# A change to a kernel

A Trainium2 kernel in raw Bass. Each change is traced through the code before it is run; then its result is given, and at the end why.

## The inputs

From the reference program:

~~~python
kernel_name = 'mk_recurrent_d1_jaxref_r8_2b962f'
~~~

The reference program's inputs, by name, type and shape:

~~~text
L0_attn_x: float32 [16, 256, 128]
L0_attn_wq: float32 [32, 4, 4]
L0_attn_wk: float32 [32, 4, 4]
L0_attn_wv: float32 [32, 4, 4]
L0_attn_wi: float32 [4, 384]
L0_attn_bi: float32 [4]
L0_attn_wf: float32 [4, 384]
L0_attn_bf: float32 [4]
L0_attn_ln_w: float32 [128]
L0_ffn_router_w: float32 [128, 8]
L0_ffn_router_b: float32 [8]
L0_ffn_w1: float32 [8, 128, 1024]
L0_ffn_b1: float32 [8, 1024]
L0_ffn_w2: float32 [8, 512, 128]
L0_ffn_b2: float32 [8, 128]
~~~

## The kernel

This version passes the check below. Parts that the changes do not touch are left out, as marked.

~~~python
from contextlib import ExitStack
import concourse.bass as bass
from concourse import mybir
F32 = mybir.dt.float32
F32R = mybir.dt.float32r
BF16 = mybir.dt.bfloat16
I32 = mybir.dt.int32
ALU = mybir.AluOpType
ACT = mybir.ActivationFunctionType
AX = mybir.AxisListType
P = 128
def mlstm_moe_block(nc, x, wq, wk, wv, wi, bi, wf, bf, ln_w, router_w, router_b, w1, b1, w2, b2, out):
    B, S, D = x.shape
    NTOK = B * S
    T = NTOK // P
    NH = bi.shape[0]
    DH = D // NH
    DA = DH + 1
    E = w1.shape[0]
    H2 = w1.shape[2]
    HID = H2 // 2
    HC = HID // P
    R = B * NH
    NBLK = T + E - 1
    NX = 4
    CH = 3
    assert NBLK % CH == 0 and S == 2 * P and D == P and R == 64
    NCH = NBLK // CH
    XG = 4
# ... lines 30 to 39 stand in the diff
    BIG = 3.0e38
    xs_dram = nc.dram_tensor("xs_sorted", (NBLK * P, D), F32).ap()
    ys_dram = nc.dram_tensor("ys_sorted", (NBLK * P, D), F32).ap()
    x_t = x.rearrange("b (k p) d -> p (b k) d", p=P)
    out_t = out.rearrange("b (k p) d -> p (b k) d", p=P)
    ctx = ExitStack()
    with ctx:
        def sb(name, shape, dt=F32):
            return ctx.enter_context(nc.sbuf_tensor(name, shape, dt))
        def sem(name):
            return ctx.enter_context(nc.semaphore(name))
        x_sb = sb("x_sb", [P, T, D])
        xn = sb("xn", [P, T, D])
        yg = xn
        xnT = sb("xnT", [P, NTOK])
        u_all = sb("u_all", [P, T, NH, DA])
        w1_sb = sb("w1_sb", [P, E * H2])
# ... lines 57 to 63 left out
        zeros = sb("zeros", [P, S])
# ... lines 65 to 69 left out
        blk_start = sb("blk_start", [P, NBLK])
        row_i = sb("row_i", [P, 1], I32)
        row_m = sb("row_m", [P, 1], I32)
        row_e = sb("row_e", [P, 1])
        nat = sb("nat", [P, 3, 4])
# ... lines 75 to 78 left out
        gates_raw = sb("gates_raw", [2 * NH, 3 * D])
        gates_w = sb("gates_w", [2 * NH, D])
        gate_cols = sb("gate_cols", [P, GW + P])
        gate_bias = sb("gate_bias", [1, 2 * R])
        rw_sb = sb("rw_sb", [P, E])
        rb_sb = sb("rb_sb", [P, E])
        gamma = sb("gamma", [P, D])
        b_parts = sb("b_parts", [P, H2 + D], BF16)
        stats = sb("stats", [P, T, 6])
        mv = sb("mv", [P, T, 2])
        NR = 64
        veps = sb("veps", [P, NR])
# ... lines 91 to 94 left out
        rstd = sb("rstd", [P, T])
        nmr = sb("nmr", [P, T])
# ... lines 97 to 99 left out
        oh = sb("oh", [P, E, T], BF16)
        cnt = sb("cnt", [P, E, T])
        csum = sb("csum", [P, E, T])
        pos3 = sb("pos3", [P, E, T])
        ecount = sb("ecount", [P, E])
        ecount_i = sb("ecount_i", [P, E], I32)
        epad_i = sb("epad_i", [P, E], I32)
        epad = sb("epad", [P, E])
        eend = sb("eend", [P, E])
        edelta = sb("edelta", [P, E])
        posf = sb("posf", [P, T])
        pos = sb("pos", [P, T], I32)
        bcmp = sb("bcmp", [P, NBLK, E])
        bexp = sb("bexp", [P, NBLK])
        bexp_i = sb("bexp_i", [P, NBLK], I32)
        bhot = sb("bhot", [P, NBLK], BF16)
        bhot_x = sb("bhot_x", [P, NBLK, P], BF16)
        ig = sb("ig", [R, S])
        fg = sb("fg", [R, S])
        ga = sb("ga", [R, S])
        gb = sb("gb", [R, S])
        gc = sb("gc", [R, S])
        lf = sb("lf", [R, S])
        fsum = sb("fsum", [R, S])
        gg = sb("gg", [R, S])
        mm = sb("mm", [R, S])
        nm = sb("nm", [R, S])
        nm2 = sb("nm2", [P, S], F32R)
        eo_row = sb("eo_row", [R, P])
        w_row = sb("w_row", [R, P])
        fl_row = sb("fl_row", [R, S])
        tm = sb("tm", [P, 6, R])
# ... lines 132 to 141 left out
        sq = cm[:, 1, :, :, :].rearrange("p k h s -> p (k h s)").rearrange("p (t h d) -> p t h d", t=GT, h=NH)
        ssum = sb("ssum", [P, GT * NH])
        den = sb("den", [P, GT * NH])
        rden = sb("rden", [P, GT * NH])
        coef = sb("coef", [P, GT * NH])
        xsT = sb("xsT", [P, 2, P])
# ... lines 148 to 160 stand in the diff
        s_w2 = sem("s_w2")
        s_chain = sem("s_chain")
        s_nat = sem("s_nat")
        s_wT = sem("s_wT")
        s_wbd = sem("s_wbd")
        s_gw = sem("s_gw")
        s_xn = sem("s_xn")
        s_xT = sem("s_xT")
        s_xTe = sem("s_xTe")
        s_lg = sem("s_lg")
        s_gp = sem("s_gp")
        s_oh = sem("s_oh")
        s_cnt = sem("s_cnt")
        s_pos = sem("s_pos")
        s_scat = sem("s_scat")
        s_bexp = sem("s_bexp")
        s_bhot = sem("s_bhot")
        s_abs = sem("s_abs")
        s_u = sem("s_u")
        s_w = sem("s_w")
        s_ln = sem("s_ln")
        s_mm = sem("s_mm")
        s_rows = sem("s_rows")
# ... lines 184 to 192 left out
        s_dm = sem("s_dm")
# ... lines 194 to 199 left out
        s_oe = sem("s_oe")
# ... lines 201 to 212 left out
        s_yg = [sem(f"s_yg{i}") for i in range(NG)]
        s_norm = sem("s_norm")
        s_yt = sem("s_yt")
        s_fin = sem("s_fin")
        s_out = sem("s_out")
        NSMALL = 12
        block = ctx.enter_context(nc.Block())
        @block.sync
# ... lines 221 to 246 stand in the diff
                             ys_sb[:, c % 2, :, :]).then_inc(s_yst[c % 2], 16)
            sp.wait_ge(s_scat, 16 * T)
            for c in range(NCH):
                if c >= NX:
                    sp.wait_ge(s_xsp, (c - NX + 1) * CH)
                sp.dma_start(xs_sb[:, c % NX, :, :],
                             xs_dram[c * CH * P:(c + 1) * CH * P, :].rearrange("(n p) d -> p n d", p=P)).then_inc(s_xs[c % NX], 16)
                if c >= NX - 1:
# ... lines 255 to 263 stand in the diff
            pool.memset(zeros[:, :], 0.0).then_inc(s_zero, 1)
            pool.memset(ident[:, :], 0.0).then_inc(s_const, 1)
            pool.memset(block4[:, :], 1.0).then_inc(s_const, 1)
# ... lines 267 to 273 left out
            pool.affine_select(out=b4, in_=b4, compare_op=ALU.is_ge, fill=0.0,
                               base=0, pattern=[[-4, P // 4], [0, 4]], channel_multiplier=1).then_inc(s_const, 1)
            pool.affine_select(out=head_mask[:, :, :], in_=head_mask[:, :, :], compare_op=ALU.is_ge, fill=0.0,
                               base=0, pattern=[[-DH, NH], [0, DA]], channel_multiplier=1).then_inc(s_const, 1)
            pool.affine_select(out=pick_f[:, :], in_=pick_f[:, :], compare_op=ALU.not_equal, fill=1.0,
                               base=0, pattern=[[-1, R]], channel_multiplier=1).then_inc(s_const, 1)
# ... lines 280 to 284 left out
            pool.affine_select(out=head_mask[:, :, :], in_=head_mask[:, :, :], compare_op=ALU.is_ge, fill=0.0,
                               base=DH - 1, pattern=[[DH, NH], [0, DA]], channel_multiplier=-1).then_inc(s_const, 1)
            pool.affine_select(out=pick_f[:, :], in_=pick_f[:, :], compare_op=ALU.not_equal, fill=1.0,
                               base=-R, pattern=[[-1, R]], channel_multiplier=1).then_inc(s_const, 1)
# ... lines 289 to 291 left out
                      allow_small_or_imprecise_dtypes=True).then_inc(s_const, 1)
            pool.iota(blk_start[:, :], [[P, NBLK]], base=0, channel_multiplier=0,
                      allow_small_or_imprecise_dtypes=True).then_inc(s_const, 1)
# ... lines 295 to 305 stand in the diff
                if b >= 2:
                    pool.wait_ge(s_stp, b - 1)
                pool.tensor_tensor(vw[:, b % 2, :, :], va[:, b % 2, 0, :, :],
                                   tm[:, 3, NH * b:NH * (b + 1)].unsqueeze(2).to_broadcast([P, NH, DA]),
                                   ALU.mult).then_inc(s_vw, 1)
                for k in range(2):
                    pool.wait_ge(s_dm, 2 * b + k + 1)
                    d = dm[:, b % 2, k, :, :]
                    pool.affine_select(out=d, in_=d, compare_op=ALU.is_ge, fill=0.0, base=0,
# ... lines 315 to 344 stand in the diff
                    act.wait_ge(s_o, b - 1)
                act.activation(kT[:, b % 2, :], bank[0][:, S:2 * S], ACT.Copy)
                for h in range(NH):
                    hs = slice(h * DH, (h + 1) * DH)
                    act.activation(qm[hs, b % 2, h, :], bank[0][hs, 0:S], ACT.Copy)
                act.activation(q1[:, b % 2, :], bank[0][:, P:S], ACT.Copy).then_inc(s_qke, 1)
            def decay(b):
# ... lines 352 to 355 left out
                for k in range(2):
                    for h in range(NH):
                        src = bank[2 + h // 2][:, (h % 2) * S + k * P:(h % 2) * S + (k + 1) * P]
# ... lines 359 to 373 stand in the diff
                    act.wait_ge(s_uu, j - 1)
                act.activation(th[:, j % 2, :], bank[2 * (j % 2) + 1][:, :], ACT.Tanh, scale=0.5).then_inc(s_th, 1)
            def prodT(j):
# ... lines 377 to 379 left out
                act.activation(uT[:, j % 2, :, :], bank[5][:, :], ACT.Copy, scale=0.5).then_inc(s_ute, 1)
            for j in range(NBLK + 1):
                if j < NBLK:
# ... lines 383 to 392 stand in the diff
            def link(ins):
                chain[0] += 1
                ins.then_inc(s_chain, 1)
                dve.wait_ge(s_chain, chain[0])
            def rsqrt(v, n):
                a, b, y, y2 = ra[:, 0:n], rb_[:, 0:n], ry[:, 0:n], ry2[:, 0:n]
                link(dve.tensor_scalar(a.bitcast(I32), v.bitcast(I32), 1, None, ALU.logical_shift_right))
                link(dve.tensor_scalar(y.bitcast(I32), a.bitcast(I32), -1.0, float(0x5F3759DF), ALU.mult, ALU.add))
                for _ in range(3):
                    link(dve.tensor_tensor(a, y, y, ALU.mult))
                    link(dve.scalar_tensor_tensor(b, a, -0.5, v, ALU.mult, ALU.mult))
                    link(dve.scalar_tensor_tensor(y2, b, 1.5, y, ALU.add, ALU.mult))
                    y, y2 = y2, y
                return y
            for g in range(LG):
                for t in range(g * TL, (g + 1) * TL):
                    if t % TG == 0:
                        dve.wait_ge(s_x[t // TG], 16)
                    last = dve.bn_stats(stats[:, t, :], x_sb[:, t, :])
                link(last)
                for t in range(g * TL, (g + 1) * TL):
                    last = dve.bn_aggr(mv[:, t, :], stats[:, t, :])
                link(last)
                gs = slice(g * TL, (g + 1) * TL)
# ... lines 417 to 424 stand in the diff
                    dve.wait_ge(s_small, 16 * NSMALL)
                    dve.wait_ge(s_const, 18)
                    for n in range(3):
                        dve.tensor_tensor(natbd[:, n, :].rearrange("p (g i) -> p g i", i=4),
                                          block4[:, :].rearrange("p (g i) -> p g i", i=4),
                                          nat[:, n, :].unsqueeze(1).to_broadcast([P, P // 4, 4]),
                                          ALU.mult).then_inc(s_nat, 1)
                    link(dve.tensor_tensor(gates_w[:, :], gates_raw[:, 0:D], gates_raw[:, D:2 * D], ALU.add))
                    dve.tensor_tensor(gates_raw[:, 0:D], gates_w[:, :], gates_raw[:, 2 * D:3 * D], ALU.add).then_inc(s_nat, 1)
                    dve.memset(gate_cols[:, :], 0.0).then_inc(s_chain, 1)
                    chain[0] += 1
                    dve.tensor_copy(pick[:, :], pick_f[:, :]).then_inc(s_nat, 1)
                    dve.tensor_scalar(gamma[:, :], gamma[:, :], 1.0, None, ALU.add).then_inc(s_chain, 1)
# ... lines 438 to 440 left out
                    dve.wait_ge(s_chain, chain[0])
                    dve.tensor_copy(row_e[:, :], row_m[:, :]).then_inc(s_chain, 1)
# ... lines 443 to 463 stand in the diff
            link(dve.tensor_reduce(rmax[:, :], lg[:, :, :], AX.X, ALU.max))
            link(dve.tensor_tensor(r1[:, :, :], lg[:, :, :], rmax[:, :].unsqueeze(2).to_broadcast([P, T, E]), ALU.is_equal))
            link(dve.tensor_tensor(lg[:, :, :], r1[:, :, :], desc8[:, :].unsqueeze(1).to_broadcast([P, T, E]), ALU.mult))
# ... lines 467 to 515 stand in the diff
            dve.wait_ge(s_tmp, 1)
# ... lines 517 to 522 stand in the diff
                    dve.wait_ge(s_o, b - 1)
                    dve.wait_ge(s_vw, b - 1)
                dve.tensor_copy(va[:, b % 2, :, :, 0:DH],
                                bank[1][:, :].rearrange("p (k h d) -> p k h d", k=2, d=DH)[:, :, 0:NH, :]).then_inc(s_ve, 1)
                dve.tensor_copy(kt[:, b % 2, :], bank[1][:, P:2 * P]).then_inc(s_ve2, 1)
            def scores(b):
                for k in range(2):
# ... lines 530 to 533 left out
                    dve.tensor_tensor(cm[:, b % 2, k, :, :], dm[:, b % 2, k, :, :],
                                      bank[4 + k][:, :].rearrange("p (h s) -> p h s", h=NH), ALU.mult).then_inc(s_cm, 1)
            def state(b):
# ... lines 537 to 539 left out
                dve.tensor_tensor(st[:, b % 2, :, :], head_mask[:, :, :],
                                  bank[6][:, 0:NH * DA].rearrange("p (h d) -> p h d", h=NH), ALU.mult).then_inc(s_st, 1)
            def outputs(b):
                dve.wait_ge(s_o, b + 1)
                hd = "p (h d) -> p h d"
                n = NH * DA
                dve.tensor_copy(u_all[:, 2 * b, :, :], bank[7][:, 0:n].rearrange(hd, h=NH))
                link(dve.tensor_tensor(ot[:, :, :], bank[7][:, 2 * n:3 * n].rearrange(hd, h=NH),
                                       tm[:, 2, NH * b:NH * (b + 1)].unsqueeze(2).to_broadcast([P, NH, DA]), ALU.mult))
                dve.tensor_tensor(u_all[:, 2 * b + 1, :, :], ot[:, :, :], bank[7][:, n:2 * n].rearrange(hd, h=NH),
                                  ALU.add).then_inc(s_oe, 1)
            def attention(b0, b1_):
                evac_v(b0)
                for b in range(b0, b1_):
                    state(b)
                    scores(b)
# ... lines 556 to 587 stand in the diff
                if j >= 2:
                    dve.wait_ge(s_h, j - 1)
                dve.tensor_copy(xsT[:, j % 2, :], bank[4][:, 0:P]).then_inc(s_xse, 1)
            def product(j):
# ... lines 592 to 594 left out
                dve.scalar_tensor_tensor(uu[:, j % 2, :], th[:, j % 2, :], 1.0, bank[2 * (j % 2)][:, :],
                                         ALU.add, ALU.mult).then_inc(s_uu, 1)
            def evac_y(j):
                dve.wait_ge(s_yp, j + 1)
# ... lines 599 to 605 stand in the diff
                    evac_xs(j + 1)
                if j < NBLK:
# ... lines 608 to 630 stand in the diff
                    last = pe.transpose(bank[q % 2][:, i * P:(i + 1) * P], xn[:, 4 * q + i, :], ident[:, :])
                last.then_inc(s_xT, 1)
            def logits(q):
                pe.wait_ge(s_xTe, q + 1)
                for t in range(4 * q, 4 * q + 4):
                    last = pe.matmul(bank[2][:, t * E:(t + 1) * E], xnT[:, t * P:(t + 1) * P], rw_sb[:, :],
# ... lines 637 to 639 left out
            def gates(b):
                pe.matmul(bank[6][:, 0:S], gate_cols[:, GW - NH * b:GW - NH * b + P], xnT[:, b * S:(b + 1) * S],
                          start=(b == 0), stop=False)
            pe.wait_ge(s_const, 18)
            for q in range(T // 4):
                transposes(q)
                if q == 0:
                    pe.wait_ge(s_nat, 5)
                    for n in range(3):
                        pe.transpose(bank[4][:, n * P:(n + 1) * P], natbd[:, n, :], ident[:, :])
# ... lines 650 to 665 stand in the diff
                last = pe.transpose(bank[7][:, n * R:(n + 1) * R], v, idr)
            last.then_inc(s_tmp, 1)
            def project(b):
                xb = xnT[:, b * S:(b + 1) * S]
                if b >= 1:
                    pe.wait_ge(s_qke, b)
                pe.matmul(bank[0][:, 0:S], wbd[:, 0, :], xb, start=True, stop=True)
                pe.matmul(bank[0][:, S:2 * S], wvk[:, 1, :], xb, start=True, stop=True).then_inc(s_qkp, 1)
# ... lines 674 to 677 left out
                pe.matmul(bank[1][:, 2 * P:3 * P], xnT[:, b * S + P:(b + 1) * S], wvk[:, 0, :], start=True, stop=True).then_inc(s_vp, 1)
# ... lines 679 to 685 left out
            def attention(b0, b1_):
                project(b0)
                for b in range(b0, b1_):
                    pe.wait_ge(s_qke, b + 1)
                    if b >= 1:
                        pe.wait_ge(s_cm, 2 * b)
                    for k in range(2):
                        pe.matmul(bank[4 + k][:, :], kT[:, b % 2, k * P:(k + 1) * P],
                                  qm[:, b % 2, :, k * P:(k + 1) * P], start=True, stop=True).then_inc(s_sc, 1)
                    pe.wait_ge(s_vw, b + 1)
                    pe.wait_ge(s_ve2, b + 1)
                    if b >= 1:
                        pe.wait_ge(s_st, b)
                    pe.matmul(bank[6][:, 0:NH * DA], kt[:, b % 2, :],
                              vw[:, b % 2, :, :].rearrange("p h d -> p (h d)"), start=True, stop=True).then_inc(s_stp, 1)
                    if b + 1 < b1_:
                        project(b + 1)
                    if b >= 1:
                        pe.wait_ge(s_oe, b)
                    n = NH * DA
                    for k in range(2):
                        pe.wait_ge(s_cm, 2 * b + k + 1)
                        for h in range(NH):
                            pe.matmul(bank[7][:, k * n + h * DA:k * n + (h + 1) * DA], cm[:, b % 2, k, h, :],
                                      va[:, b % 2, k, h, :], start=True, stop=True)
                    pe.wait_ge(s_st, b + 1)
                    pe.matmul(bank[7][:, 2 * n:3 * n], q1[:, b % 2, :],
                              st[:, b % 2, :, :].rearrange("p h d -> p (h d)"), start=True, stop=True).then_inc(s_o, 1)
# ... lines 714 to 737 left out
            def down(j, e2):
# ... lines 739 to 741 left out
                yb = bank[6][:, 0:D]
                pe.matmul(yb, bhot_x[:, j, :], b_parts[:, H2:H2 + D], start=True, stop=False)
                for c in range(HC):
                    last = pe.matmul(yb, uT[:, j % 2, c, :], w2_sb[:, bass.ds(e2 + c * D, D)],
                                     start=False, stop=(c == HC - 1))
# ... lines 747 to 752 stand in the diff
            for j in range(NBLK + 2):
                if j + 1 < NBLK:
                    rowsT(j + 1)
                if j < NBLK:
                    e = pe.value_load(bexp_i[0:1, j:j + 1], min_val=0, max_val=E - 1)
                    hidden(j, e * H2)
                if 1 <= j <= NBLK:
                    productT(j - 1)
                if j >= 2:
                    e = pe.value_load(bexp_i[0:1, j - 2:j - 1], min_val=0, max_val=E - 1)
# ... lines 763 to 782 left out
~~~

## The check

Each version is built for the chip and then run in the instruction-level simulator with its race detector on. The run must end, and the outputs must be finite and agree with the reference within bounds. A version can fail by a data race, a semaphore race, a deadlock, NaN or inf, wrong values, a read of memory that it has not written, or a refusal by the build. The simulator fills memory that was never written with NaN and refuses most reads of bytes that still belong to an earlier tile.

## Change 1, to the kernel above

~~~diff
--- before.py
+++ after.py
@@ -30,10 +30,10 @@
     TG = T // XG
     LG = 2
     TL = T // LG
-    BA = 8
-    BG = 4
-    NG = B // BG
-    GT = 2 * BG
+    BA = 9
+    GROUPS = [(0, 4), (4, 4), (8, 4), (12, 2), (14, 2)]
+    NG = len(GROUPS)
+    GT = 8
     EPS_LN = 1e-5
     EPS_N = 1e-8
     GW = R - NH
@@ -148,13 +148,17 @@
         th = dm[:, 0, :, :, :].rearrange("p k h s -> p k (h s)")
         uT = dm[:, 1, :, :, :]
         uu = cm[:, 0, :, :, :].rearrange("p k h s -> p k (h s)")
-        yt = w1_sb[:, 0:T * D].rearrange("p (g t d) -> p g t d", g=NG, d=D)
+        yt = w1_sb[:, 0:T * D].rearrange("p (t d) -> p t d", d=D)
         b_f = dm[0:E, :, :, :, :].rearrange("p a k h s -> p (a k h s)")[:, 0:H2 + D]
         b_r = cm[0:E, :, :, :, :].rearrange("p a k h s -> p (a k h s)")[:, 0:H2 + D]
         bank = [ctx.enter_context(nc.psum_tensor(f"bank{i}", [P, 512], F32)) for i in range(8)]
         s_x = [sem(f"s_x{i}") for i in range(XG)]
         s_small = sem("s_small")
         s_const = sem("s_const")
+        s_bp = sem("s_bp")
+        s_xna = sem("s_xna")
+        s_rs = sem("s_rs")
+        s_ig = sem("s_ig")
         s_zero = sem("s_zero")
         s_fill = sem("s_fill")
         s_w1 = sem("s_w1")
@@ -221,26 +225,13 @@
         def _(sp):
             for i in range(XG):
                 sp.dma_start(x_sb[:, i * TG:(i + 1) * TG, :], x_t[:, i * TG:(i + 1) * TG, :]).then_inc(s_x[i], 16)
-                if i == 0:
-                    for n, w in enumerate((wq, wk, wv)):
-                        sp.dma_start(nat[:, n, :], w.rearrange("h o i -> (h o) i")).then_inc(s_small, 16)
-                    sp.dma_start(rw_sb[:, :], router_w).then_inc(s_small, 16)
-                    sp.dma_start(rb_sb[:, :], router_b.partition_broadcast(P)).then_inc(s_small, 16)
-                    sp.dma_start(gates_raw[0:NH, :], wi).then_inc(s_small, 16)
-                    sp.dma_start(gates_raw[NH:2 * NH, :], wf).then_inc(s_small, 16)
-                    for n, v in enumerate((bi, bf)):
-                        sp.dma_start(gate_bias[0:1, n * R:(n + 1) * R].rearrange("p (b h) -> p b h", h=NH),
-                                     v.partition_broadcast(B).unsqueeze(0)).then_inc(s_small, 16)
-                    sp.dma_start(gamma[:, :], ln_w.partition_broadcast(P)).then_inc(s_small, 16)
-                    sp.dma_start(b_f[:, 0:H2], b1).then_inc(s_small, 16)
-                    sp.dma_start(b_f[:, H2:H2 + D], b2).then_inc(s_small, 16)
-            sp.wait_ge(s_zero, 1)
-            sp.dma_start(xs_dram.rearrange("(n p) d -> p n d", p=P),
-                         zeros[:, 0:D].unsqueeze(1).to_broadcast([P, NBLK, D])).then_inc(s_fill, 16)
             for e in range(E):
                 sp.dma_start(w1_sb[:, e * H2:(e + 1) * H2], w1[e]).then_inc(s_w1, 16)
             sp.dma_start(w2_sb[:, :].rearrange("p (e c d) -> p e c d", e=E, c=HC),
                          w2.rearrange("e (c p) d -> p e c d", p=P)).then_inc(s_w2, 16)
+            sp.wait_ge(s_zero, 1)
+            sp.dma_start(xs_dram.rearrange("(n p) d -> p n d", p=P),
+                         zeros[:, 0:D].unsqueeze(1).to_broadcast([P, NBLK, D])).then_inc(s_fill, 16)
             def store(c):
                 sp.wait_ge(s_ye, CH * (c + 1))
                 sp.dma_start(ys_dram[c * CH * P:(c + 1) * CH * P, :].rearrange("(n p) d -> p n d", p=P),
@@ -255,9 +246,10 @@
                     store(c - NX + 1)
             for c in range(NCH - NX + 1, NCH):
                 store(c)
-            for g in range(NG):
+            for g, (b0, nb) in enumerate(GROUPS):
+                ts = slice(2 * b0, 2 * (b0 + nb))
                 sp.wait_ge(s_fin, g + 1)
-                sp.dma_start(out_t[:, g * GT:(g + 1) * GT, :], yt[:, g, :, :]).then_inc(s_out, 16)
+                sp.dma_start(out_t[:, ts, :], yt[:, ts, :]).then_inc(s_out, 16)
             sp.wait_ge(s_out, 16 * NG)
         @block.gpsimd
         def _(pool):
@@ -295,11 +287,21 @@
             pool.iota(row_i[:, :], [[0, 1]], base=0, channel_multiplier=1).then_inc(s_const, 1)
             pool.memset(va[:, :, :, :, DH:DA], 1.0).then_inc(s_ones, 1)
             pool.memset(qm[:, :, :, :], 0.0).then_inc(s_ones, 1)
-            pool.wait_ge(s_fill, 16)
-            pool.wait_ge(s_pos, 1)
-            for t in range(T):
-                pool.indirect_dma_start(xs_dram, bass.IndirectOffsetOnAxis(ap=pos[:, t:t + 1], axis=0),
-                                        xn[:, t, :], None).then_inc(s_scat, 16)
+            pool.wait_ge(s_small, 16 * NSMALL)
+            pool.memset(b_parts[:, :], 0.0).then_inc(s_bp, 1)
+            pool.wait_ge(s_bp, 1)
+            pool.tensor_copy(b_parts[0:E, :], b_f).then_inc(s_bp, 1)
+            pool.wait_ge(s_bp, 2)
+            pool.tensor_tensor(b_r, b_f, b_parts[0:E, :], ALU.subtract).then_inc(s_bp, 1)
+            pool.wait_ge(s_bp, 3)
+            pool.tensor_copy(b_parts[32:32 + E, :], b_r).then_inc(s_bp, 1)
+            pool.wait_ge(s_bp, 4)
+            pool.tensor_copy(b_f, b_parts[32:32 + E, :]).then_inc(s_bp, 1)
+            pool.wait_ge(s_bp, 5)
+            pool.tensor_tensor(b_r, b_r, b_f, ALU.subtract).then_inc(s_bp, 1)
+            pool.wait_ge(s_bp, 6)
+            pool.tensor_copy(b_parts[64:64 + E, :], b_r).then_inc(s_bp, 1)
+            pool.wait_ge(s_bp, 7)
             def batch_masks(b):
                 pool.wait_ge(s_ve, b + 1)
                 pool.wait_ge(s_tm, 1)
@@ -315,30 +317,61 @@
                                        pattern=[[0, NH], [1, P]], channel_multiplier=-1).then_inc(s_dsel, 1)
             for b in range(BA):
                 batch_masks(b)
+                if b == 0:
+                    pool.wait_ge(s_fill, 16)
+                    pool.wait_ge(s_pos, 1)
+                else:
+                    for t in range((b - 1) * T // (BA - 1), b * T // (BA - 1)):
+                        pool.indirect_dma_start(xs_dram, bass.IndirectOffsetOnAxis(ap=pos[:, t:t + 1], axis=0),
+                                                xn[:, t, :], None).then_inc(s_scat, 16)
+            batch_masks(BA)
             pool.wait_ge(s_yst[0], 16 * ((NCH + 1) // 2))
             pool.wait_ge(s_yst[1], 16 * (NCH // 2))
-            per = T // (B - BA)
             for b in range(BA, B):
-                for t in range((b - BA) * per, (b - BA + 1) * per):
+                for t in range((b - BA) * T // (B - BA), (b - BA + 1) * T // (B - BA)):
+                    g = [2 * b0 <= t < 2 * (b0 + nb) for b0, nb in GROUPS].index(True)
                     pool.indirect_dma_start(yg[:, t, :], None, ys_dram,
                                             bass.IndirectOffsetOnAxis(ap=pos[:, t:t + 1], axis=0))\
-                        .then_inc(s_yg[t // GT], 16)
-                batch_masks(b)
+                        .then_inc(s_yg[g], 16)
+                if b + 1 < B:
+                    batch_masks(b + 1)
         @block.scalar
         def _(act):
-            for q in range(T // 4):
-                act.wait_ge(s_xT, q + 1)
-                act.activation(xnT[:, q * 512:(q + 1) * 512], bank[q % 2][:, :], ACT.Copy).then_inc(s_xTe, 1)
+            for n, w in enumerate((wq, wk, wv)):
+                act.dma_start(nat[:, n, :], w.rearrange("h o i -> (h o) i")).then_inc(s_small, 16)
+            act.dma_start(rw_sb[:, :], router_w).then_inc(s_small, 16)
+            act.dma_start(gates_raw[0:NH, :], wi).then_inc(s_small, 16)
+            act.dma_start(gates_raw[NH:2 * NH, :], wf).then_inc(s_small, 16)
+            for n, v in enumerate((bf, bi)):
+                act.dma_start(gate_bias[0:1, n * R:(n + 1) * R].rearrange("p (b h) -> p b h", h=NH),
+                              v.partition_broadcast(B).unsqueeze(0)).then_inc(s_small, 16)
+            act.dma_start(rb_sb[:, :], router_b.partition_broadcast(P)).then_inc(s_small, 16)
+            act.dma_start(gamma[:, :], ln_w.partition_broadcast(P)).then_inc(s_small, 16)
+            act.dma_start(b_f[:, 0:H2], b1).then_inc(s_small, 16)
+            act.dma_start(b_f[:, H2:H2 + D], b2).then_inc(s_small, 16)
+            for g in range(LG):
+                act.wait_ge(s_rs, g + 1)
+                for t in range(g * TL + 1, (g + 1) * TL, 2):
+                    act.activation(xn[:, t, :], x_sb[:, t, :], ACT.Identity, scale=rstd[:, t:t + 1],
+                                   bias=nmr[:, t:t + 1]).then_inc(s_xna, 1)
+                    if t % 4 == 3 and t // 4 >= 1:
+                        q = t // 4 - 1
+                        act.wait_ge(s_xT, q + 1)
+                        act.activation(xnT[:, q * 512:(q + 1) * 512], bank[q % 2][:, :], ACT.Copy).then_inc(s_xTe, 1)
+            q = T // 4 - 1
+            act.wait_ge(s_xT, q + 1)
+            act.activation(xnT[:, q * 512:(q + 1) * 512], bank[q % 2][:, :], ACT.Copy).then_inc(s_xTe, 1)
+            act.wait_ge(s_gp, 1)
+            act.activation(ga[:, :], bank[6][0:R, 0:S], ACT.Abs).then_inc(s_abs, 1)
             act.wait_ge(s_abs, 1)
             act.activation(gb[:, :], ga[:, :], ACT.Exp, scale=-1.0).then_inc(s_u, 1)
+            act.activation(ig[:, :], bank[6][R:2 * R, 0:S], ACT.Copy).then_inc(s_ig, 1)
             act.wait_ge(s_w, 1)
             act.activation(lf[:, :], gc[:, :], ACT.Ln).then_inc(s_ln, 1)
-            act.wait_ge(s_mm, 1)
+            act.wait_ge(s_mm, 2)
+            act.activation(w_row[:, :], gg[:, 0:P], ACT.Exp, bias=nm[:, P - 1:P]).then_inc(s_rows, 1)
             act.activation(eo_row[:, :], mm[:, P:S], ACT.Exp, scale=-1.0, bias=mm[:, P - 1:P]).then_inc(s_rows, 1)
-            act.activation(w_row[:, :], gg[:, 0:P], ACT.Exp, bias=nm[:, P - 1:P]).then_inc(s_rows, 1)
             act.activation(fl_row[:, :], ga[:, :], ACT.Exp, scale=-1.0).then_inc(s_rows, 1)
-            act.wait_ge(s_bhot, 1)
-            act.activation(bhot_x[:, :, :], bhot[:, :].unsqueeze(2).to_broadcast([P, NBLK, P]), ACT.Copy).then_inc(s_bexp, 1)
             def evac_qk(b):
                 act.wait_ge(s_qkp, b + 1)
                 if b >= 2:
@@ -359,15 +392,20 @@
                         last = act.activation(dm[:, b % 2, k, h, :], src, ACT.Exp,
                                               bias=tm[:, k, NH * b + h:NH * b + h + 1])
                     last.then_inc(s_dm, 1)
-            def attention(b0, b1_):
+            def attention(b0, b1_, finish={}):
                 evac_qk(b0)
                 decay(b0)
                 for b in range(b0, b1_):
                     if b + 1 < b1_:
                         evac_qk(b + 1)
                         decay(b + 1)
+                    if b in finish:
+                        tanh_y(finish[b])
             act.wait_ge(s_ones, 2)
+            act.wait_ge(s_bp, 7)
             attention(0, BA)
+            act.wait_ge(s_bhot, 1)
+            act.activation(bhot_x[:, :, :], bhot[:, :].unsqueeze(2).to_broadcast([P, NBLK, P]), ACT.Copy).then_inc(s_bexp, 1)
             def glu(j):
                 act.wait_ge(s_h, j + 1)
                 if j >= 2:
@@ -383,10 +421,14 @@
                     glu(j)
                 if j >= 1:
                     prodT(j - 1)
-            attention(BA, B)
-            for g in range(NG):
-                act.wait_ge(s_yg[g], 16 * GT)
-                act.activation(yt[:, g, :, :], yg[:, g * GT:(g + 1) * GT, :], ACT.Tanh, scale=0.5).then_inc(s_yt, 1)
+            def tanh_y(g):
+                b0, nb = GROUPS[g]
+                ts = slice(2 * b0, 2 * (b0 + nb))
+                act.wait_ge(s_yg[g], 16 * 2 * nb)
+                act.activation(yt[:, ts, :], yg[:, ts, :], ACT.Tanh, scale=0.5).then_inc(s_yt, 1)
+            attention(BA, B, {11: 0, 13: 1, 15: 2})
+            for g in range(3, NG):
+                tanh_y(g)
         @block.vector
         def _(dve):
             chain = [0]
@@ -417,8 +459,9 @@
                 link(dve.tensor_scalar(veps[:, 0:TL], mv[:, gs, 1], EPS_LN, None, ALU.add))
                 y = rsqrt(veps[:, 0:TL], TL)
                 link(dve.tensor_copy(rstd[:, gs], y))
-                link(dve.scalar_tensor_tensor(nmr[:, gs], mv[:, gs, 0], -1.0, rstd[:, gs], ALU.mult, ALU.mult))
-                for t in range(g * TL, (g + 1) * TL):
+                dve.scalar_tensor_tensor(nmr[:, gs], mv[:, gs, 0], -1.0, rstd[:, gs], ALU.mult, ALU.mult).then_inc(s_rs, 1)
+                dve.wait_ge(s_rs, g + 1)
+                for t in range(g * TL, (g + 1) * TL, 2):
                     dve.tensor_scalar(xn[:, t, :], x_sb[:, t, :], rstd[:, t:t + 1], nmr[:, t:t + 1],
                                       ALU.mult, ALU.add).then_inc(s_xn, 1)
                 if g == 0:
@@ -443,21 +486,14 @@
                     chain[0] += 1
                     dve.wait_ge(s_wT, 1)
                     link(dve.tensor_copy(wbd[:, :, :], bank[4][:, 0:3 * P].rearrange("p (n m) -> p n m", n=3)))
-                    link(dve.tensor_copy(gate_cols[:, GW:GW + NH], bank[4][:, 3 * P:3 * P + NH]))
-                    link(dve.tensor_copy(gate_cols[:, GW + R:GW + R + NH], bank[4][:, 3 * P + NH:3 * P + 2 * NH]))
+                    link(dve.tensor_copy(gate_cols[:, GW + R:GW + R + NH], bank[4][:, 3 * P:3 * P + NH]))
+                    link(dve.tensor_copy(gate_cols[:, GW:GW + NH], bank[4][:, 3 * P + NH:3 * P + 2 * NH]))
                     link(dve.tensor_scalar(wvk[:, 1, :], wbd[:, 1, :], float(DH) ** -0.5, None, ALU.mult))
                     link(dve.tensor_reduce(vmean[:, :], wbd[:, 2, :].rearrange("p (h d) -> p h d", h=NH), AX.X, ALU.add))
                     link(dve.tensor_scalar(vmean[:, :], vmean[:, :], -1.0 / DH, None, ALU.mult))
                     dve.tensor_tensor(wvk[:, 0, :].rearrange("p (h d) -> p h d", h=NH),
                                       wbd[:, 2, :].rearrange("p (h d) -> p h d", h=NH),
                                       vmean[:, :].unsqueeze(2).to_broadcast([P, NH, DH]), ALU.add).then_inc(s_wbd, 1)
-            link(dve.memset(b_parts[:, :], 0.0))
-            link(dve.tensor_copy(b_parts[0:E, :], b_f[:, :]))
-            link(dve.tensor_tensor(b_r[:, :], b_f[:, :], b_parts[0:E, :], ALU.subtract))
-            link(dve.tensor_copy(b_parts[32:32 + E, :], b_r[:, :]))
-            link(dve.tensor_copy(b_f[:, :], b_parts[32:32 + E, :]))
-            link(dve.tensor_tensor(b_r[:, :], b_r[:, :], b_f[:, :], ALU.subtract))
-            link(dve.tensor_copy(b_parts[64:64 + E, :], b_r[:, :]))
             dve.wait_ge(s_lg, 1)
             link(dve.tensor_tensor(lg[:, :, :], bank[2][:, 0:T * E].rearrange("p (t e) -> p t e", e=E),
                                    rb_sb[:, :].unsqueeze(1).to_broadcast([P, T, E]), ALU.add))
@@ -467,49 +503,18 @@
             link(dve.tensor_reduce(rmax[:, :], lg[:, :, :], AX.X, ALU.max))
             dve.tensor_tensor(oh[:, :, :].rearrange("p e t -> p t e"), rmax[:, :].unsqueeze(2).to_broadcast([P, T, E]),
                               desc8[:, :].unsqueeze(1).to_broadcast([P, T, E]), ALU.is_equal).then_inc(s_oh, 1)
-            dve.wait_ge(s_cnt, 1)
-            link(dve.tensor_copy(cnt[:, :, :], bank[3][:, 0:E * T].rearrange("p (e t) -> p e t", e=E)))
-            flat = "p e t -> p (e t)"
-            link(dve.tensor_tensor_scan(csum[:, :, :].rearrange(flat), cnt[:, :, :].rearrange(flat),
-                                        zeros[:, 0:E * T], 0.0, ALU.add, ALU.add))
-            link(dve.tensor_reduce(ecount[:, :], cnt[:, :, :], AX.X, ALU.add))
-            link(dve.tensor_scalar(ecount_i[:, :], ecount[:, :], float(P - 1), None, ALU.add))
-            link(dve.tensor_scalar(epad_i[:, :], ecount_i[:, :], 7, 7, ALU.logical_shift_right, ALU.logical_shift_left))
-            link(dve.tensor_copy(epad[:, :], epad_i[:, :]))
-            link(dve.tensor_tensor_scan(eend[:, :], epad[:, :], zeros[:, 0:E], 0.0, ALU.add, ALU.add))
-            link(dve.tensor_tensor(edelta[:, :], eend[:, :], epad[:, :], ALU.subtract))
-            link(dve.tensor_tensor(edelta[:, :], edelta[:, :], csum[:, :, T - 1], ALU.subtract))
-            link(dve.tensor_tensor(edelta[:, :], edelta[:, :], ecount[:, :], ALU.add))
-            link(dve.tensor_tensor(csum[:, :, :], csum[:, :, :], cnt[:, :, :], ALU.subtract))
-            link(dve.tensor_tensor(csum[:, :, :], csum[:, :, :], edelta[:, :].unsqueeze(2).to_broadcast([P, E, T]), ALU.add))
-            link(dve.tensor_tensor(pos3[:, :, :], csum[:, :, :], bank[3][:, E * T:2 * E * T].rearrange("p (e t) -> p e t", e=E), ALU.add))
-            link(dve.tensor_tensor(pos3[:, :, :], pos3[:, :, :], oh[:, :, :], ALU.mult))
-            link(dve.tensor_reduce(posf[:, :], pos3[:, :, :].rearrange("p e t -> p t e"), AX.X, ALU.add))
-            dve.tensor_copy(pos[:, :], posf[:, :]).then_inc(s_pos, 1)
-            link(dve.tensor_tensor(bcmp[:, :, :], blk_start[:, :].unsqueeze(2).to_broadcast([P, NBLK, E]),
-                                   eend[:, :].unsqueeze(1).to_broadcast([P, NBLK, E]), ALU.is_ge))
-            link(dve.tensor_reduce(bexp[:, :], bcmp[:, :, :], AX.X, ALU.add))
-            link(dve.tensor_scalar(bexp[:, :], bexp[:, :], float(E - 1), None, ALU.min))
-            link(dve.tensor_copy(bexp_i[:, :], bexp[:, :]))
-            dve.tensor_scalar(bhot[:, :], bexp[:, :], row_e[:, :], None, ALU.is_equal).then_inc(s_bhot, 1)
-            dve.wait_ge(s_gp, 1)
-            link(dve.tensor_copy(ig[:, :], bank[6][0:R, 0:S]))
-            link(dve.tensor_copy(fg[:, :], bank[6][R:2 * R, 0:S]))
-            link(dve.tensor_scalar(gb[:, :], fg[:, :], -1.0, None, ALU.mult))
-            dve.tensor_tensor(ga[:, :], fg[:, :], gb[:, :], ALU.max).then_inc(s_abs, 1)
             dve.wait_ge(s_u, 1)
             link(dve.tensor_scalar(gc[:, :], gb[:, :], 1.0, None, ALU.add))
-            dve.scalar_tensor_tensor(ga[:, :], gc[:, :], -1.0, gb[:, :], ALU.add, ALU.subtract).then_inc(s_w, 1)
+            dve.scalar_tensor_tensor(gb[:, :], gc[:, :], -1.0, gb[:, :], ALU.add, ALU.subtract).then_inc(s_w, 1)
             dve.wait_ge(s_ln, 1)
             dve.wait_ge(s_w, 1)
-            link(dve.reciprocal(gb[:, :], gc[:, :]))
-            link(dve.tensor_tensor(gb[:, :], ga[:, :], gb[:, :], ALU.mult))
-            link(dve.tensor_tensor(gc[:, :], lf[:, :], gb[:, :], ALU.subtract))
-            link(dve.scalar_tensor_tensor(lf[:, :], fg[:, :], 0.0, gc[:, :], ALU.min, ALU.subtract))
+            link(dve.tensor_tensor(gc[:, :], gb[:, :], lf[:, :], ALU.subtract))
+            link(dve.scalar_tensor_tensor(lf[:, :], bank[6][0:R, 0:S], 0.0, gc[:, :], ALU.min, ALU.add))
             link(dve.tensor_tensor_scan(fsum[:, :], lf[:, :], zeros[0:R, :], 0.0, ALU.add, ALU.add))
+            dve.wait_ge(s_ig, 1)
             link(dve.tensor_tensor(gg[:, :], ig[:, :], fsum[:, :], ALU.subtract))
             link(dve.tensor_tensor_scan(mm[:, :], gg[:, :], gg[:, :], -BIG, ALU.max, ALU.max))
-            link(dve.tensor_tensor(ga[:, :], fsum[:, :], mm[:, :], ALU.add))
+            dve.tensor_tensor(ga[:, :], fsum[:, :], mm[:, :], ALU.add).then_inc(s_mm, 1)
             link(dve.tensor_scalar(nm[:, :], mm[:, :], -1.0, None, ALU.mult))
             link(dve.tensor_copy(nm2[0:R, :], nm[:, :]))
             dve.tensor_tensor(nm2[R:2 * R, :], nm[:, :], nm2[0:R, :].bitcast(F32), ALU.subtract).then_inc(s_mm, 1)
@@ -517,6 +522,36 @@
             dve.tensor_copy(tm[:, :, :], bank[7][:, 0:6 * R].rearrange("p (n r) -> p n r", n=6)).then_inc(s_tm, 1)
             dve.wait_ge(s_tm, 1)
             dve.wait_ge(s_ones, 2)
+            dve.wait_ge(s_bp, 7)
+            def routing(part):
+                flat = "p e t -> p (e t)"
+                if part == 0:
+                    dve.wait_ge(s_cnt, 1)
+                    link(dve.tensor_copy(cnt[:, :, :], bank[3][:, 0:E * T].rearrange("p (e t) -> p e t", e=E)))
+                    link(dve.tensor_tensor_scan(csum[:, :, :].rearrange(flat), cnt[:, :, :].rearrange(flat),
+                                                zeros[:, 0:E * T], 0.0, ALU.add, ALU.add))
+                    link(dve.tensor_reduce(ecount[:, :], cnt[:, :, :], AX.X, ALU.add))
+                if part == 1:
+                    link(dve.tensor_scalar(ecount_i[:, :], ecount[:, :], float(P - 1), None, ALU.add))
+                    link(dve.tensor_scalar(epad_i[:, :], ecount_i[:, :], 7, 7, ALU.logical_shift_right, ALU.logical_shift_left))
+                    link(dve.tensor_copy(epad[:, :], epad_i[:, :]))
+                    link(dve.tensor_tensor_scan(eend[:, :], epad[:, :], zeros[:, 0:E], 0.0, ALU.add, ALU.add))
+                    link(dve.tensor_tensor(edelta[:, :], eend[:, :], epad[:, :], ALU.subtract))
+                    link(dve.tensor_tensor(edelta[:, :], edelta[:, :], csum[:, :, T - 1], ALU.subtract))
+                    link(dve.tensor_tensor(edelta[:, :], edelta[:, :], ecount[:, :], ALU.add))
+                    link(dve.tensor_tensor(csum[:, :, :], csum[:, :, :], cnt[:, :, :], ALU.subtract))
+                    link(dve.tensor_tensor(csum[:, :, :], csum[:, :, :], edelta[:, :].unsqueeze(2).to_broadcast([P, E, T]), ALU.add))
+                    link(dve.tensor_tensor(pos3[:, :, :], csum[:, :, :], bank[3][:, E * T:2 * E * T].rearrange("p (e t) -> p e t", e=E), ALU.add))
+                    link(dve.tensor_tensor(pos3[:, :, :], pos3[:, :, :], oh[:, :, :], ALU.mult))
+                    link(dve.tensor_reduce(posf[:, :], pos3[:, :, :].rearrange("p e t -> p t e"), AX.X, ALU.add))
+                    dve.tensor_copy(pos[:, :], posf[:, :]).then_inc(s_pos, 1)
+                if part == 2:
+                    link(dve.tensor_tensor(bcmp[:, :, :], blk_start[:, :].unsqueeze(2).to_broadcast([P, NBLK, E]),
+                                           eend[:, :].unsqueeze(1).to_broadcast([P, NBLK, E]), ALU.is_ge))
+                    link(dve.tensor_reduce(bexp[:, :], bcmp[:, :, :], AX.X, ALU.add))
+                    link(dve.tensor_scalar(bexp[:, :], bexp[:, :], float(E - 1), None, ALU.min))
+                    link(dve.tensor_copy(bexp_i[:, :], bexp[:, :]))
+                    dve.tensor_scalar(bhot[:, :], bexp[:, :], row_e[:, :], None, ALU.is_equal).then_inc(s_bhot, 1)
             def evac_v(b):
                 dve.wait_ge(s_vp, b + 1)
                 if b >= 2:
@@ -556,32 +591,55 @@
                     if b + 1 < b1_:
                         evac_v(b + 1)
                     outputs(b)
-            def normalise(g):
-                ts = slice(g * GT, (g + 1) * GT)
-                uv = u_all[:, ts, :, 0:DH]
-                n = GT * NH
-                dve.wait_ge(s_oe, BG * (g + 1))
-                link(dve.tensor_tensor(sq[:, :, :, :], uv, uv, ALU.mult))
-                link(dve.tensor_reduce(ssum[:, :], sq[:, :, :, :], AX.X, ALU.add))
-                rs = u_all[:, ts, :, DH]
-                dn = den[:, :].rearrange("p (t h) -> p t h", h=NH)
-                rd = rden[:, :].rearrange("p (t h) -> p t h", h=NH)
-                link(dve.tensor_scalar(rd, rs, -1.0, None, ALU.mult))
-                link(dve.tensor_tensor(dn, rd, rs, ALU.max))
-                fl = tm[:, 4:6, g * BG * NH:(g + 1) * BG * NH].rearrange("p k (b h) -> p b k h", h=NH)
-                link(dve.tensor_tensor(den[:, :].rearrange("p (b k h) -> p b k h", k=2, h=NH),
-                                       den[:, :].rearrange("p (b k h) -> p b k h", k=2, h=NH), fl, ALU.max))
-                link(dve.tensor_scalar(den[:, :], den[:, :], EPS_N, None, ALU.add))
-                link(dve.reciprocal(rden[:, :], den[:, :]))
-                link(dve.scalar_tensor_tensor(ssum[:, :], ssum[:, :], 1.0 / DH, rden[:, :], ALU.mult, ALU.mult))
-                link(dve.tensor_tensor(ssum[:, :], ssum[:, :], rden[:, :], ALU.mult))
-                link(dve.tensor_scalar(veps[:, 0:n], ssum[:, :], EPS_LN, None, ALU.add))
-                y = rsqrt(veps[:, 0:n], n)
-                link(dve.scalar_tensor_tensor(coef[:, :], y, 0.5, rden[:, :], ALU.mult, ALU.mult))
-                link(dve.tensor_tensor(sq[:, :, :, :], uv,
-                                       coef[:, :].rearrange("p (t h) -> p t h", h=NH).unsqueeze(3).to_broadcast([P, GT, NH, DH]), ALU.mult))
-                link(dve.tensor_tensor(uv, sq[:, :, :, :],
-                                       gamma[:, :].rearrange("p (h d) -> p h d", h=NH).unsqueeze(1).to_broadcast([P, GT, NH, DH]), ALU.mult))
+                    if b in (0, 1, 2):
+                        routing(b)
+                    for step, g, part in {11: [("n", 2, 0), ("n", 2, 1), ("f", 0, 0)], 12: [("n", 2, 2), ("n", 2, 3)],
+                                          13: [("n", 3, 0), ("n", 3, 1), ("f", 1, 0)],
+                                          14: [("n", 3, 2), ("n", 3, 3)]}.get(b, []):
+                        if step == "n":
+                            normalise(g, part)
+                        else:
+                            finish(g)
+            def normalise(g, part):
+                b0, nb = GROUPS[g]
+                nt = 2 * nb
+                n = nt * NH
+                uv = u_all[:, 2 * b0:2 * b0 + nt, :, 0:DH]
+                rs = u_all[:, 2 * b0:2 * b0 + nt, :, DH]
+                dn = den[:, 0:n].rearrange("p (t h) -> p t h", h=NH)
+                rd = rden[:, 0:n].rearrange("p (t h) -> p t h", h=NH)
+                if part == 0:
+                    dve.wait_ge(s_oe, b0 + nb)
+                    link(dve.tensor_tensor(sq[:, 0:nt, :, :], uv, uv, ALU.mult))
+                    link(dve.tensor_reduce(ssum[:, 0:n], sq[:, 0:nt, :, :], AX.X, ALU.add))
+                if part == 1:
+                    link(dve.tensor_scalar(rd, rs, -1.0, None, ALU.mult))
+                    link(dve.tensor_tensor(dn, rd, rs, ALU.max))
+                    fl = tm[:, 4:6, b0 * NH:(b0 + nb) * NH].rearrange("p k (b h) -> p b k h", h=NH)
+                    d4 = den[:, 0:n].rearrange("p (b k h) -> p b k h", k=2, h=NH)
+                    link(dve.tensor_tensor(d4, d4, fl, ALU.max))
+                    link(dve.tensor_scalar(den[:, 0:n], den[:, 0:n], EPS_N, None, ALU.add))
+                    link(dve.reciprocal(rden[:, 0:n], den[:, 0:n]))
+                    link(dve.scalar_tensor_tensor(ssum[:, 0:n], ssum[:, 0:n], 1.0 / DH, rden[:, 0:n], ALU.mult, ALU.mult))
+                    link(dve.tensor_tensor(ssum[:, 0:n], ssum[:, 0:n], rden[:, 0:n], ALU.mult))
+                    link(dve.tensor_scalar(veps[:, 0:n], ssum[:, 0:n], EPS_LN, None, ALU.add))
+                if part == 2:
+                    y = rsqrt(veps[:, 0:n], n)
+                    link(dve.scalar_tensor_tensor(coef[:, 0:n], y, 0.5, rden[:, 0:n], ALU.mult, ALU.mult))
+                if part == 3:
+                    link(dve.tensor_tensor(sq[:, 0:nt, :, :], uv,
+                                           coef[:, 0:n].rearrange("p (t h) -> p t h", h=NH).unsqueeze(3).to_broadcast([P, nt, NH, DH]), ALU.mult))
+                    link(dve.tensor_tensor(uv, sq[:, 0:nt, :, :],
+                                           gamma[:, :].rearrange("p (h d) -> p h d", h=NH).unsqueeze(1).to_broadcast([P, nt, NH, DH]), ALU.mult))
+            def finish(g):
+                b0, nb = GROUPS[g]
+                ts = slice(2 * b0, 2 * (b0 + nb))
+                y = yt[:, ts, :]
+                hd = "p t (h d) -> p t h d"
+                dve.wait_ge(s_yt, g + 1)
+                link(dve.scalar_tensor_tensor(y, y, 1.0, yg[:, ts, :], ALU.add, ALU.mult))
+                link(dve.tensor_tensor(y.rearrange(hd, h=NH), y.rearrange(hd, h=NH), u_all[:, ts, :, 0:DH], ALU.mult))
+                dve.tensor_tensor(y, y, x_sb[:, ts, :], ALU.add).then_inc(s_fin, 1)
             attention(0, BA)
             def evac_xs(j):
                 dve.wait_ge(s_xsp, j + 1)
@@ -599,7 +657,6 @@
                 if j >= 2 * CH and j % CH == 0:
                     dve.wait_ge(s_yst[j // CH % 2], 16 * (j // CH // 2))
                 dve.tensor_copy(ys_sb[:, (j // CH) % 2, j % CH, :], bank[6][:, 0:D]).then_inc(s_ye, 1)
-            NA = BA // BG
             evac_xs(0)
             for j in range(NBLK + 2):
                 if j + 1 < NBLK:
@@ -608,23 +665,18 @@
                     product(j)
                 if j >= 2:
                     evac_y(j - 2)
-                if j in (6, 16):
-                    normalise((j - 6) // 10)
+                if 4 <= j < 20 and j % 2 == 0:
+                    normalise((j - 4) // 8, (j - 4) // 2 % 4)
             attention(BA, B)
-            for g in range(NG):
-                if g >= NA:
-                    normalise(g)
-                ts = slice(g * GT, (g + 1) * GT)
-                y = yt[:, g, :, :]
-                dve.wait_ge(s_yt, g + 1)
-                link(dve.scalar_tensor_tensor(y, y, 1.0, yg[:, ts, :], ALU.add, ALU.mult))
-                hd = "p t (h d) -> p t h d"
-                link(dve.tensor_tensor(y.rearrange(hd, h=NH), y.rearrange(hd, h=NH), u_all[:, ts, :, 0:DH], ALU.mult))
-                dve.tensor_tensor(y, y, x_sb[:, ts, :], ALU.add).then_inc(s_fin, 1)
+            for part in range(4):
+                normalise(4, part)
+            for g in range(2, NG):
+                finish(g)
         @block.tensor
         def _(pe):
             def transposes(q):
-                pe.wait_ge(s_xn, 4 * (q + 1))
+                pe.wait_ge(s_xn, 2 * (q + 1))
+                pe.wait_ge(s_xna, 2 * (q + 1))
                 if q >= 2:
                     pe.wait_ge(s_xTe, q - 1)
                 for i in range(4):
@@ -650,16 +702,22 @@
                     pe.transpose(bank[4][:, 3 * P:3 * P + 2 * NH], gates_raw[:, 0:D], ident[0:2 * NH, 0:2 * NH]).then_inc(s_wT, 1)
                 if q >= 1:
                     logits(q - 1)
+                if q == T // 8:
+                    pe.wait_ge(s_wbd, 1)
+                    for b in range(2 * q):
+                        gates(b)
+                elif q > T // 8:
+                    gates(2 * q - 2)
+                    gates(2 * q - 1)
             logits(T // 4 - 1)
-            pe.wait_ge(s_wbd, 1)
-            for b in range(B):
-                gates(b)
+            gates(B - 2)
+            gates(B - 1)
             pe.matmul(bank[6][:, 0:S], gate_bias[0:1, :], onesrow[0:1, :], start=False, stop=True).then_inc(s_gp, 1)
             pe.wait_ge(s_oh, 1)
             ohf = oh[:, :, :].rearrange("p e t -> p (e t)")
             pe.matmul(bank[3][:, 0:E * T], ones_bf[:, :], ohf, start=True, stop=True)
             pe.matmul(bank[3][:, E * T:2 * E * T], tril[:, :], ohf, start=True, stop=True).then_inc(s_cnt, 1)
-            pe.wait_ge(s_mm, 1)
+            pe.wait_ge(s_mm, 2)
             pe.wait_ge(s_rows, 3)
             idr = ident[0:R, 0:R]
             for n, v in enumerate((gg[:, 0:P], gg[:, P:S], eo_row[:, :], w_row[:, :], fl_row[:, 0:P], fl_row[:, P:S])):
@@ -747,6 +805,7 @@
                 last.then_inc(s_yp, 1)
             pe.wait_ge(s_w1, 16 * E)
             pe.wait_ge(s_w2, 16)
+            pe.wait_ge(s_bp, 7)
             pe.wait_ge(s_bexp, 1)
             experts = []
             rowsT(0)
~~~

### Trace

Step 1. Inventory in diff order.
- Constants: BA 8→9, `GROUPS` of five, GT=8.
- `yt` becomes a flat [P, T, D] view. New semaphores s_bp, s_xna, s_rs, s_ig.
- SP: the small loads move to the ACT queue, the zero fill of `xs_dram` goes after the weights, and output goes per group.
- Pool: it now builds `b_parts` (7 s_bp increments). The s_fill and s_pos waits and the scatters move inside the batch loop, the gathers are regrouped, and `batch_masks` runs one ahead.
- ACT: it normalises odd tiles, interleaves the xnT copies, takes Abs and the `ig` copy from bank 6, reorders the rows; `bhot_x` moves after attention and `tanh_y` is interleaved.
- DVE: even tiles only, gate columns swapped, a shorter log-sigmoid, s_mm now counts 2. `routing` is cut into three parts inside attention; `normalise` and `finish` are split.
- PE: transposes wait on two semaphores, `gates` are interleaved, it waits s_mm 2 and s_bp 7.

Step 2. Sizes. R=64 with R = B*NH, S=256. `GROUPS` ends at 16, so B=16, NH=4, T=32, DH=32, TL=16. Group tiles are 8+8+8+4+4=32. The scatters in trips b=1..8 cover t from 0 to 32 (4 each). The gathers in b=9..15 use bounds (b-9)*32//7, ending at 32. Both totals cover every tile.

Step 3. Small loads. 3 nat, 1 rw, 2 gates_raw, 2 bias, 1 rb, 1 gamma and 2 biases make 12, which is `NSMALL`. They are plain DMAs; the Trainium skill allows ACT to issue those.

Step 4. Do odd and even tiles reach the transposes? ACT waits `act.wait_ge(s_rs, g + 1)`, which DVE raises after the s_x waits, the linked `rstd` and `nmr`. For q=0, tiles 0 and 2 give s_xn 2, tiles 1 and 3 give s_xna 2. For q=7 both are 16. ACT at t=7 waits s_xT 1, at t=15 s_xT 3, at t=31 s_xT 7, then 8. PE at q=2 needs s_xTe 1, which ACT gives at t=7. No cycle here.

Step 5. Gates. At q=4, `logits(3)` has waited s_xTe 4, so xnT columns 0..2047 exist, and `gates(0..7)` read just those. q=7 reads batches 12 and 13 (columns up to 3583), covered by s_xTe 7. 14 and 15 follow `logits(7)`. `pe.wait_ge(s_wbd, 1)` precedes the first; gate_cols is linked ahead of s_wbd.

Step 6. Is the gate swap consistent? The wi columns go to `GW + R`, hence rows 64..127, and the bias is ordered (bf, bi). Rows 0..63 hold f. Log-sigmoid: `gb` = (gc-1)-u, `gc` = gb - ln, `lf` = min(f,0)+gc; the dropped divide by gc scales only a rounding term. `ig` comes from rows 64.., and DVE takes `dve.wait_ge(s_ig, 1)` before reading it. DVE's bank 6 read uses rows 0..63, other quadrants than ACT's. ga gives s_mm 1 and nm2 gives 2; ACT and PE both wait 2.

Step 7. b_parts on Pool. memset, copy, subtract, copy, copy, subtract, copy make 7, with a wait between each pair, which is what the Trainium skill asks between Pool instructions that read partitions another core wrote. The operands are all SBUF. b_f lies in dm and b_r in cm; ACT, DVE and PE all wait s_bp 7 before attention or the expert loop.

Step 8. Pool's batch loop. Trip b=0 runs `batch_masks(0)`, then
`pool.wait_ge(s_fill, 16)` and `pool.wait_ge(s_pos, 1)`.
Only afterwards does trip b=1 call `batch_masks(1)`. s_fill arrives from SP after s_zero without needing attention. Who raises s_pos?

Step 9. The only increment is `dve.tensor_copy(pos[:, :], posf[:, :]).then_inc(s_pos, 1)` under `if part == 1`. DVE calls it as `outputs(b)` then `if b in (0, 1, 2): routing(b)`, so part 1 comes after `outputs(1)`. That begins with `dve.wait_ge(s_o, b + 1)`, that is s_o ≥ 2.

Step 10. s_o reaches 2 at the end of PE's trip b=1. Earlier in that trip PE executes `pe.wait_ge(s_vw, b + 1)`, that is s_vw ≥ 2. s_vw is raised by the Pool `tensor_tensor(vw[:, b % 2, ...` inside `batch_masks(b)`, one per batch. After batch 0 it is 1. The second needs `batch_masks(1)`, which stands behind Pool's s_pos wait.

Step 11. Can anything break the loop? Pool's stream is in order, and no other printed line raises s_vw, s_pos or s_o. `routing(0)` raises no s_pos. DVE in trip 1 may stop even earlier, in `state(1)`, since PE's s_stp 2 matmul lies behind the same s_vw wait. The chain is Pool waits s_pos, DVE waits PE, PE waits s_vw 2, Pool owes s_vw 2. It closes on every schedule. In the old text the s_pos wait stood before all masks, but the whole routing stood before DVE's attention, so no loop existed.

Step 12. Bank 3. `routing(0)` reads `bank[3][:, 0:E * T]` after `outputs(0)`, yet ACT's decay takes `bank[2 + h // 2]` as source, so for h=2,3 batch 0's and 1's decay values already fill all 512 columns of bank 3 by then. The PE lines that write them are left out, but the ACT read shows them. So the counts would be overwritten before they are copied: wrong routing. Would this show as a race before the stall? If the writes sit in `project`, `project(1)` comes before the s_o 1 matmul on PE, and `outputs(0)` waits for s_o 1, so those writes are ordered before the read. PE issues `project(2)` only after the s_vw 2 wait, which is never met. ACT's decay(1) reading bank 3 beside DVE is read against read; the Trainium skill calls that a collision on the same bank and quadrant, so a report of it remains possible.

Step 13. The rest. `bhot_x` after attention, `tanh_y` and `finish` come beyond the stall. s_yt order is 0,1,2,3,4 on ACT, matching DVE's waits g+1.

Step 14. Ranking. The cycle over s_pos, s_o and s_vw is certain and stops the run at batch 1. The bank 3 clobber is a second fault whose wrong values would appear only in outputs that the run never reaches; a bank report before the stall is less likely. The forecast is a hang.

Verdict before the run: it deadlocks (chance of passing: 2 in 100).

### Result

The version failed with a data race.

~~~text
PsumBankConflict: PSUM bank conflict (core 0): DVE READ(bank3) and the earlier Activation READ(bank3) both use PSUM bank 3, partitions 0-31, and nothing orders them: the earlier instruction is Activation instruction #71 and engine DVE is only synchronized with Activation instructions through #57.
Prior Instruction I-589 : ACT Activation out=[dt.float32@dm_set+1920:[[2048, 128], [1, 128]]] in=[dt.float32@bank3_set+384:[[512, 128], [1, 128]], dt.float32@tm_set+71:[[384, 128], [1, 1]], 1, 0] func=ActivationFunctionType.Exp  update:S[s_dm]++1
Current Instruction I-1332 : DVE TensorCopy wait:S[s_cnt]>=1 out=[dt.float32@cnt_set:[[256, 128], [1, 256]]] in=[dt.float32@bank3_set:[[512, 128], [1, 256]]]  update:S[s_chain]++1
~~~

## Trying a fix

Step 12 named this report: `tm_set+71` and `dm_set+1920` mark Activation instruction #71 as `decay(1)`, k=1, h=3, beside the DVE copy of `cnt`. DVE has seen Activation only through #57. Both `bank[3]` reads need to precede `s_mm` 2. Steps 8 to 11's cycle needs curing too.

~~~diff
--- before.py
+++ after.py
@@ -318,8 +318,8 @@
             for b in range(BA):
                 batch_masks(b)
-                if b == 0:
+                if b == 1:
                     pool.wait_ge(s_fill, 16)
                     pool.wait_ge(s_pos, 1)
-                else:
+                if b >= 1:
                     for t in range((b - 1) * T // (BA - 1), b * T // (BA - 1)):
                         pool.indirect_dma_start(xs_dram, bass.IndirectOffsetOnAxis(ap=pos[:, t:t + 1], axis=0),
@@ -507,4 +507,7 @@
             link(dve.tensor_scalar(gc[:, :], gb[:, :], 1.0, None, ALU.add))
             dve.scalar_tensor_tensor(gb[:, :], gc[:, :], -1.0, gb[:, :], ALU.add, ALU.subtract).then_inc(s_w, 1)
+            dve.wait_ge(s_cnt, 1)
+            link(dve.tensor_copy(cnt[:, :, :], bank[3][:, 0:E * T].rearrange("p (e t) -> p e t", e=E)))
+            link(dve.tensor_copy(pos3[:, :, :], bank[3][:, E * T:2 * E * T].rearrange("p (e t) -> p e t", e=E)))
             dve.wait_ge(s_ln, 1)
             dve.wait_ge(s_w, 1)
@@ -527,6 +530,4 @@
                 flat = "p e t -> p (e t)"
                 if part == 0:
-                    dve.wait_ge(s_cnt, 1)
-                    link(dve.tensor_copy(cnt[:, :, :], bank[3][:, 0:E * T].rearrange("p (e t) -> p e t", e=E)))
                     link(dve.tensor_tensor_scan(csum[:, :, :].rearrange(flat), cnt[:, :, :].rearrange(flat),
                                                 zeros[:, 0:E * T], 0.0, ALU.add, ALU.add))
@@ -542,5 +543,5 @@
                     link(dve.tensor_tensor(csum[:, :, :], csum[:, :, :], cnt[:, :, :], ALU.subtract))
                     link(dve.tensor_tensor(csum[:, :, :], csum[:, :, :], edelta[:, :].unsqueeze(2).to_broadcast([P, E, T]), ALU.add))
-                    link(dve.tensor_tensor(pos3[:, :, :], csum[:, :, :], bank[3][:, E * T:2 * E * T].rearrange("p (e t) -> p e t", e=E), ALU.add))
+                    link(dve.tensor_tensor(pos3[:, :, :], csum[:, :, :], pos3[:, :, :], ALU.add))
                     link(dve.tensor_tensor(pos3[:, :, :], pos3[:, :, :], oh[:, :, :], ALU.mult))
                     link(dve.tensor_reduce(posf[:, :], pos3[:, :, :].rearrange("p e t -> p t e"), AX.X, ALU.add))
~~~

Both halves of bank 3 reach SBUF in linked copies before DVE raises `s_mm` to 2, which PE awaits before attention. Pool now issues `batch_masks(1)` before waiting on `s_pos`, so `s_vw` can reach 2 and `outputs(1)` can finish. All 32 scatters remain, and no buffer is added. The main risk is a later fault hidden by this early stop, in the interleaved normalisation or left-out waits; success remains the likelier outcome. Chance of passing: 80 in 100.

The patched version passed the check.

The pass confirms that nothing unordered or stalled remains in the simulator; the patched version was not run on a chip. The patch cures: both `bank[3]` reads come before attention, and Pool takes `batch_masks(1)` before its `s_pos` wait. Neither hunk was run alone, so the cycle itself stays a reading. It gives up only that `routing` reads the bank inside attention; the three parts stay. The printed lines show no further place to mend.

## Why change 1 failed

Step 12 cites the rule, and the message reports its breach: ScalarE and VectorE reading one bank and quadrant at once raise `PSUM_COLLISION` and can get wrong data. A chip is exposed whenever the reads overlap. Before the change all of `routing` stood ahead of `s_mm`, on which ACT and PE wait before attention; the late copy lost that order. The second rule: no engine may wait for what its own later instruction must release.

The trace in hindsight. Step 12 found the place and the pair: "ACT's decay(1) reading bank 3 beside DVE is read against read". It then left it as a report that "remains possible", and step 14 called it "less likely" than the stall. Step 12 asked what would show before the stall, but no step asked which wait orders the two reads. `decay(1)` has no printed dependence on the second `s_vw`, and `routing(0)` stands in DVE's trip 0, while the cycle stops PE in trip 1. The detector asks for an order, not for overlap in time, so the race comes first. Step 6's "other quadrants than ACT's" fits only the `ig` copy: ACT's Abs reads rows 0..63 of bank 6 too, and there the wait on `s_u` orders it before DVE's read.

The cycle of steps 8 to 11 follows from the printed lines, but no run reached it. The patched version does not have it. The likely overwrite of the counts, the other half of step 12, rests on PE lines that are left out; the early copies guard against it too.

To carry over. When a PSUM access is moved, find the wait that orders it against every other engine's access to the same bank and 32-partition quadrant, reads included. If a deadlock is also found, check whether the unordered pair lies before the stall, since it is then reported first.
